# Gated cross-attention, recurrent gates, self-attention and an eight-expert routed feed-forward

A Trainium2 kernel in raw Bass, and a series of changes to it. Each change is traced through the code, then its result is given.

The kernel runs eight cross-attention jobs of kind "A", whose tails step a three-gate recurrent state `cT`, then jobs of kind "X" and "S", and at the end a loop over eight experts. Each engine walks the same `schedule` with its own steps class, and `step` holds a front, mid, back and tail job in one loop of 19 slots. TensorE sums into 2 KiB PSUM banks: `g[0]` and `g[1]` are handed on by `claim`, which waits for the last reader's semaphore, while `p1`, `p2` and `po` serve scores and weighted sums. ScalarE evacuates banks and computes exponentials and tanh gates, VectorE does norms, sums and the state update, and GpSimd does subtractions, powers and the scatter. Counting semaphores attached to the producing instructions order the work across engines.

## The inputs

The reference program's inputs, by name, type and shape:

~~~text
x: float32 [8, 256, 256]
ctx_1024: float32 [8, 256, 256]
g_xattn: float32 [2]
g_ffn: float32 [2]
L0_xattn_Wq: float32 [256, 256]
L0_xattn_bq: float32 [256]
L0_xattn_Wk: float32 [256, 256]
L0_xattn_bk: float32 [256]
L0_xattn_Wv: float32 [256, 256]
L0_xattn_bv: float32 [256]
L0_xattn_Wo: float32 [256, 256]
L0_xattn_bo: float32 [256]
L0_ffn_wf: float32 [256, 256]
L0_ffn_uf: float32 [256, 256]
L0_ffn_bf: float32 [256]
L0_ffn_wi: float32 [256, 256]
L0_ffn_ui: float32 [256, 256]
L0_ffn_bi: float32 [256]
L0_ffn_wc: float32 [256, 256]
L0_ffn_uc: float32 [256, 256]
L0_ffn_bc: float32 [256]
L0_ffn_wo: float32 [256, 256]
L0_ffn_uo: float32 [256, 256]
L0_ffn_bo: float32 [256]
L0_ffn_in_c: float32 [256]
L1_xattn_Wk: float32 [256, 256]
L1_xattn_bk: float32 [256]
L1_xattn_Wv: float32 [256, 256]
L1_xattn_bv: float32 [256]
L1_xattn_Wq: float32 [256, 256]
L1_xattn_bq: float32 [256]
L1_xattn_Wo: float32 [256, 256]
L1_xattn_bo: float32 [256]
L1_ffn_wq: float32 [256, 256]
L1_ffn_bq: float32 [256]
L1_ffn_wk: float32 [256, 256]
L1_ffn_bk: float32 [256]
L1_ffn_wv: float32 [256, 256]
L1_ffn_bv: float32 [256]
L1_ffn_wo: float32 [256, 256]
L1_ffn_bo: float32 [256]
L1_ffn_ln1_g: float32 [256]
L1_ffn_ln1_b: float32 [256]
L1_ffn_ln2_g: float32 [256]
L1_ffn_ln2_b: float32 [256]
L1_ffn_wr: float32 [256, 8]
L1_ffn_w1: float32 [8, 256, 1024]
L1_ffn_b1: float32 [8, 1024]
L1_ffn_w2: float32 [8, 1024, 256]
L1_ffn_b2: float32 [8, 256]
~~~

## The kernel

This version passes the check below. Parts that the changes do not touch are left out, as marked.

~~~python
from contextlib import ExitStack
import concourse.bass as bass
from concourse import mybir
F32 = mybir.dt.float32
BF16 = mybir.dt.bfloat16
F32R = mybir.dt.float32r
U32 = mybir.dt.uint32
ALU = mybir.AluOpType
ACT = mybir.ActivationFunctionType
AX = mybir.AxisListType
P = 128
B, S, D = 8, 256, 256
H, DK = 16, 16
TT = S // P
KT = D // P
NT = B * TT
E, F, C = 8, 1024, 512
FT = F // P
CT = C // P
EPS_LN = 1e-5
EPS_F32 = 1.1920928955078125e-07
SCALE = 0.25
KEEP = 0.8
SLOTS = 6
RUNS = ((0, 3), (3, 2), (5, 1))
KROWS = SLOTS * DK
MROWS = 2
UNITS = 16
RING = 8
(W_Q0, W_K0, W_V0, W_O0, W_F, W_UF, W_I, W_UI, W_C, W_UC, W_OX, W_UO,
 W_Q1, W_K1, W_V1, W_O1, W_QS, W_KS, W_VS, W_OS) = range(20)
(C_Q0, C_K0, C_F, C_I, C_C, C_IN, C_Q1, C_K1, C_QS, C_KS) = range(10)
(R_V0, R_O0, R_OF, R_V1, R_O1, R_VS, R_OS, R_G1, R_B1, R_G2, R_B2, R_E) = range(12)
LAG = 3
SLOTS_OF = UNITS + LAG
AT_QK = (-1, 1)
AT_TAIL_STATS, AT_TAIL_APPLY, AT_LOGITS, AT_GATES, AT_RECUR, AT_XO = 0, 3, 11, (8, 10, 12), 13, 15
AT_TAIL_T = {"A": 6, "S": 10}
AT_MID = (3, 5)
AT_NEXT_SUM, AT_NEXT_STATS, AT_NEXT_VAR, AT_NEXT_APPLY, AT_NEXT_AGAIN = 7, 9, 10, 12, 14
AT_PV = (5, 9, 13, 16)
G_FRONT, G_QK, G_V, G_OUT, G_TAIL, G_GATES, G_XO, G_LOGITS = 1, 0, 0, 1, 1, (0, 1, 0), 1, 1
WEIGHTS = {"A": (W_Q0, W_K0, W_V0, W_O0), "X": (W_Q1, W_K1, W_V1, W_O1), "S": (W_QS, W_KS, W_VS, W_OS)}
COLS = {"A": (C_Q0, C_K0), "X": (C_Q1, C_K1), "S": (C_QS, C_KS)}
ROWS = {"A": (R_V0, R_O0), "X": (R_V1, R_O1), "S": (R_VS, R_OS)}
class Job:
    def __init__(self, n, kind, b, par, order=(0, 1)):
        self.n, self.kind, self.b, self.par = n, kind, b, par
        self.order = order
        self.tail = b if kind == "A" else B + b
        self.load = b if kind == "A" else B + b
def job(n, kind, b, order=(0, 1)):
    return Job(n, kind, b, n % 2, order)
def schedule(eng, steps):
    A = [job(n, "A", n) for n in range(B)]
    steps.alone(A[0], A[1])
    steps.step(-1, A[1], A[0], None, None, A[2])
    steps.step(0, A[2], A[1], A[0], None, A[3])
    with eng.Fori(0, 2) as i:
        for half in range(2):
            k = 2 * i + 1 + half
            if half == 0:
                steps.enter(k, "A", i)
            front, mid, back, prev, nxt = (Job(k + d, "A", k + d, (1 + half + d) % 2) for d in (2, 1, 0, -1, 3))
            steps.step(k, front, mid, back, prev, nxt)
        steps.leave("A")
    steps.left(5, "A", 2)
    steps.step(5, A[7], A[6], A[5], A[4], None)
    steps.step(6, None, A[7], A[6], A[5], None)
    X0 = job(B, "X", 0, (1, 0))
    steps.early(X0)
    steps.step(7, None, None, A[7], A[6], None)
    steps.early_end(X0)
    steps.after(A[7])
    steps.middle()
    X = [X0] + [job(B + b if b < 4 else 5 + 2 * b, "X", b) for b in range(1, B)]
    T = [job(12 + 2 * b if b < 5 else 16 + b, "S", b) for b in range(B)]
    steps.alone(X[0], X[1])
    steps.step(7, X[1], X[0], None, None, X[2])
    steps.step(8, X[2], X[1], X[0], None, X[3])
    steps.step(9, X[3], X[2], X[1], X[0], T[0])
    steps.step(10, T[0], X[3], X[2], X[1], X[4])
# ... lines 83 to 95 left out
    steps.step(20, T[6], T[5], T[4], X[7], T[7])
    steps.step(21, T[7], T[6], T[5], T[4], None)
    steps.step(22, None, T[7], T[6], T[5], None)
    steps.step(23, None, None, T[7], T[6], None)
    steps.after(T[7])
def wait(eng, sem, value):
    if isinstance(value, int) and value <= 0:
        return
    eng.wait_ge(sem, value)
def settle(eng, sem):
    eng.sem_inc(sem, 1)
class Chain:
    def __init__(self, eng, sem, per):
        self.eng, self.sem, self.per = eng, sem, per
        self.base, self.n = 0, 0
    def mark(self, ins):
        ins.then_inc(self.sem, 1)
        self.n += 1
    def wait(self):
        self.eng.wait_ge(self.sem, self.base + self.n)
    def link(self, ins):
        self.mark(ins)
        self.wait()
    def enter(self, name, i):
        self.start = self.base + self.n
        self.base, self.n = self.start + self.per[name] * i, 0
    def leave(self, name):
        assert self.n == self.per[name], (name, self.n)
    def left(self, name, count):
        self.base, self.n = self.start + self.per[name] * count, 0
def flamingo(nc, t):
    ctx = ExitStack()
    with ctx:
        def sb(name, shape, dt=F32):
            return ctx.enter_context(nc.sbuf_tensor("sb_" + name, shape, dt))
        def bank(name):
            return ctx.enter_context(nc.psum_tensor("ps_" + name, [P, 512], F32))
        sems = {}
        def sem(name):
            if name not in sems:
                sems[name] = ctx.enter_context(nc.semaphore(name))
            return sems[name]
# ... lines 138 to 196 left out
        with ExitStack() as attentions:
            def sa(name, shape, dt=F32):
                return attentions.enter_context(nc.sbuf_tensor("sb_" + name, shape, dt))
# ... lines 200 to 222 left out
        g = [bank("g0"), bank("g1")]
        def bk(t_, a):
            return t_[:, :].rearrange("p (a c) -> p a c", a=a)
        parts_dram = nc.dram_tensor("parts_dram", (2, 3 * DK, H * S), BF16, kind="Internal").ap()
        buf_dram = nc.dram_tensor("buf_dram", (E * C, D), F32, kind="Internal").ap()
        meta_dram = nc.dram_tensor("meta_dram", (E * C, 2), F32, kind="Internal").ap()
# ... lines 229 to 232 left out
        class SpSteps:
            def __init__(self, sp):
                self.sp = sp
            def enter(self, k, name, i):
                pass
            def leave(self, name):
                pass
            def left(self, k, name, count):
                pass
            def load_square(self, w0, w1, done):
                wv = t["weights"].rearrange("w (k p) n -> p w k n", p=P)
                self.sp.dma_start(weights[:, w0:w1, :, :], wv[:, w0:w1]).then_inc(done, 16)
            def load_more(self, k):
                sp = self.sp
# ... lines 247 to 262 left out
            def load_context(self, b):
                src = t["ctxT"].rearrange("b (k p) s -> b p k s", p=P)
                self.sp.dma_start(ctxT[:, :, :], src[bass.ds(b, 1)].rearrange("o p k s -> (o p) k s")
                                  ).then_inc(sem("context_in"), 16)
# ... lines 267 to 276 left out
            def stack(self, j, qk=(0, 1)):
# ... lines 278 to 282 left out
                for r, (s, n) in enumerate(RUNS):
                    for q in qk:
# ... lines 285 to 287 left out
                        sp.dma_start((qs, ks)[q][DK * s:DK * (s + n), j.par, :, :].rearrange("p h c -> p (h c)"),
                                     src).then_inc(sem("stacked"), 16)
            def early(self, j):
                pass
            def early_end(self, j):
                self.parts_out(j, 1)
                self.stack(j, (1,))
                self.next_context(j)
# ... lines 296 to 301 left out
            def alone(self, j, nxt):
                self.parts_out(j, 0)
                if j.order[0] == 1:
                    self.stack(j, (0,))
                    return
                self.parts_out(j, 1)
                self.stack(j)
                self.next_context(j)
# ... lines 310 to 325 left out
            def after(self, j):
                pass
            def middle(self):
                pass
# ... lines 330 to 344 left out
            def load_w1(e):
                sp.dma_start(w1f, t["w1"][bass.ds(e, 1)].rearrange("o (k p) f -> p (o k) f", p=P)
                             ).then_inc(sem("w1_in"), 16)
            def load_w2(e):
                sp.dma_start(w2f, t["w2"][bass.ds(e, 1)].rearrange("o (k p) f -> p (o k) f", p=P)
                             ).then_inc(sem("w2_in"), 16)
            slots = buf_dram.rearrange("(e s p) d -> e p s d", e=E, p=P)
            def load_slots(e, par):
                sp.dma_start(br[par], slots[bass.ds(e, 1)].rearrange("o p s d -> (o p) s d")
                             ).then_inc(sem(f"slots_in{par}"), 16)
# ... lines 355 to 391 left out
        class PoolSteps:
            def __init__(self, pool):
                self.pool = pool
                self.chain = Chain(pool, sem("pool_chain"), {"A": 0, "B": 1})
            def enter(self, k, name, i):
                self.chain.enter(name, i)
            def leave(self, name):
                self.chain.leave(name)
            def left(self, k, name, count):
                self.chain.left(name, count)
            def late_constants(self):
# ... lines 403 to 413 left out
                pool.iota(iota[:, :], [[1, E]], base=0, channel_multiplier=0,
                          allow_small_or_imprecise_dtypes=True).then_inc(sem("pool_const"), 1)
                pool.iota(meta[:, :, 0].bitcast(U32), [[0, 2], [P, NT]], base=0, channel_multiplier=1
                          ).then_inc(sem("pool_const"), 1)
# ... lines 418 to 420 left out
            def rstd(self, who, count, kind):
                wait(self.pool, sem(f"{who}_var"), count)
                a, n = (0, 1) if who == "tail" else (1, 2 if kind == "S" else 1)
                self.pool.tensor_tensor(rstd[:, a:a + n, :], ve[:, a:a + n, :], minus_half[:, 0:n, :], ALU.pow
                                        ).then_inc(sem(f"{who}_rstd"), 1)
            def rest(self, j, q):
                wait(self.pool, sem("qk_hi"), 2 * j.n + j.order[q] + 1)
                self.pool.tensor_tensor(full[:, q], full[:, q], parts[:, 0, q], ALU.subtract
                                        ).then_inc(sem("qk_rest"), 1)
            def low(self, j, q):
                wait(self.pool, sem("qk_mid"), 2 * j.n + j.order[q] + 1)
                self.pool.tensor_tensor(parts[:, 2, q], full[:, q], parts[:, 1, q], ALU.subtract
                                        ).then_inc(sem("split"), 1)
            def alone(self, j, nxt):
                self.rstd("front", j.n + 1, j.kind)
                if j.kind == "X":
                    self.rstd("front", nxt.n + 1, nxt.kind)
                for q in range(2):
                    if q == 0 or j.order[0] == 0:
                        self.rest(j, q)
                        self.low(j, q)
                if j.kind == "A":
                    self.rstd("front", nxt.n + 1, nxt.kind)
                    self.late_constants()
            def early(self, j):
                self.rest(j, 1)
            def early_end(self, j):
                self.low(j, 1)
# ... lines 449 to 481 left out
            def after(self, j):
                self.rstd("tail", j.tail + 1, j.kind)
                if j.kind == "S":
                    self.keep(j)
            def middle(self):
                pass
        @block.gpsimd
        def _(pool):
# ... lines 490 to 510 left out
            for e in range(E):
# ... lines 512 to 517 left out
                for s in range(CT):
                    pool.wait_ge(sem("y_ready"), CT * e + s + 1)
                    pool.indirect_dma_start(
                        t["out"], bass.IndirectOffsetOnAxis(meta_sb[:, CT * e + s, 0:1].bitcast(U32), 0),
                        yb[e % 2][:, s, :], None, compute_op=ALU.add).then_inc(sem("y_out"), 16)
                if e + 1 < E:
                    pool.wait_ge(sem("w2_hi"), e + 2)
                    pool.tensor_tensor(w2s[:, 1], w2f, w2s[:, 0].bitcast(F32), ALU.subtract
                                       ).then_inc(sem("w2_split"), 1)
        class ActSteps:
            def __init__(self, act):
                self.act = act
            def enter(self, k, name, i):
                pass
            def leave(self, name):
                pass
            def left(self, k, name, count):
                pass
            def gate_x(self, j):
                wait(self.act, sem("xo_sum"), j.b + 1)
                self.act.activation(xt[:, :, :], xt[:, :, :], ACT.Tanh).then_inc(sem("xo_tanh"), 1)
            def front_T(self, j):
                wait(self.act, sem("front_tr"), j.n + 1)
                wait(self.act, sem("v_mm"), j.n)
                self.act.activation(hT[:, :, :], bk(g[G_FRONT], KT), ACT.Copy).then_inc(sem("front_hT"), 1)
            def qk(self, j, q):
                wait(self.act, sem("qk_mm"), 2 * j.n + j.order[q] + 1)
                wait(self.act, sem("split"), 2 * j.n)
                for m in range(KT):
                    ins = self.act.activation(full[:, q, m, :], bk(g[G_QK], KT)[:, m, :], ACT.Identity,
                                              bias=cols[:, COLS[j.kind][q], m:m + 1])
                ins.then_inc(sem("qk_full"), 1)
            def mid_part(self, j, q):
                wait(self.act, sem("qk_rest"), 2 * j.n + j.order[q] + 1)
                wait(self.act, sem("parts_out"), 32 * j.n)
                self.act.activation(parts[:, 1, q], full[:, q], ACT.Copy).then_inc(sem("qk_mid"), 1)
            def nmax_sb(self, j):
                wait(self.act, sem("nmax_tr"), j.n + 1)
                wait(self.act, sem("nmax_in"), 16 * MROWS * j.n)
                self.act.activation(nmt[:, :], p1[0][0:32, 0:P].bitcast(BF16), ACT.Copy
                                    ).then_inc(sem("nmax_sb"), 1)
            def exp(self, j, u):
                act = self.act
                wait(act, sem("scores2"), UNITS * j.n + u + 1)
                if u % 4 == 0:
                    wait(act, sem("pv"), 4 * j.n + u // 4 - 1)
                act.activation(ring[:, u % RING], bk(p2[u % 2], 2), ACT.Exp, scale=SCALE
                               ).then_inc(sem("exp"), 1)
            def o_out(self, j, q):
                wait(self.act, sem("pv"), 4 * j.n + q + 1)
                wait(self.act, sem("o_tr"), 2 * j.n)
                self.act.activation(os_[:, q, :], po[q % 2][:, 0:S], ACT.Copy).then_inc(sem("o_sb"), 1)
            def oT(self, j):
                wait(self.act, sem("on_tr"), j.n + 1)
                wait(self.act, sem("proj_mm"), j.n)
                self.act.activation(ot[:, :, :], bk(p1[1], KT), ACT.Copy).then_inc(sem("ot_sb"), 1)
            def tail_T(self, j):
                wait(self.act, sem("tail_tr"), j.tail + 1)
                wait(self.act, sem("tail_mm"), j.tail)
                self.act.activation(tT[:, :, :], bk(g[G_TAIL], KT), ACT.Copy).then_inc(sem("tail_hT"), 1)
            def recur(self, j, q):
                wait(self.act, sem("gates_mm"), 3 * j.b + q + 1)
                wait(self.act, sem("c_new"), j.b + 1)
                for m in range(KT):
                    ins = self.act.activation(gact[:, q, m, :], bk(g[G_GATES[q]], KT)[:, m, :], ACT.Tanh,
                                              bias=hcols[:, q, m:m + 1], scale=0.5 if q < 2 else 1.0)
                ins.then_inc(sem("gates"), 1)
            def alone(self, j, nxt):
                if j.kind == "X":
                    self.gate_x(j)
                self.front_T(j)
                if nxt.kind == "X":
                    self.gate_x(nxt)
                for q in range(2):
                    if q == 0 or j.order[0] == 0:
                        self.qk(j, q)
                        self.mid_part(j, q)
            def early(self, j):
                self.qk(j, 1)
            def early_end(self, j):
                self.mid_part(j, 1)
            def step(self, k, front, mid, back, prev, nxt):
                tail = prev if prev and prev.kind != "X" else None
                if front:
                    self.front_T(front)
                if prev:
                    self.oT(prev)
                if front:
                    self.qk(front, 0)
                for u in range(SLOTS_OF):
                    if back and u < UNITS:
                        self.exp(back, u)
                    if front and u == AT_QK[1]:
                        self.qk(front, 1)
                    if front and u in AT_MID:
                        self.mid_part(front, AT_MID.index(u))
                    if tail and u == AT_TAIL_T[tail.kind]:
                        self.tail_T(tail)
                    if tail and tail.kind == "A" and u in AT_GATES:
                        self.recur(tail, AT_GATES.index(u))
                    if nxt and nxt.kind == "X" and u == AT_NEXT_SUM:
                        self.gate_x(nxt)
                    if back and u in AT_PV:
                        self.o_out(back, AT_PV.index(u))
                if mid:
                    self.nmax_sb(mid)
            def after(self, j):
                self.oT(j)
                self.tail_T(j)
                if j.kind == "A":
                    for q in range(3):
                        self.recur(j, q)
            def middle(self):
                pass
        @block.scalar
        def _(act):
            act.wait_ge(ld_cols, 32)
            act.activation(tg[:, :], gates_in[:, :], ACT.Tanh).then_inc(sem("tg_ready"), 1)
            act.wait_ge(sem("hcols"), 1)
            schedule(act, ActSteps(act))
            act.wait_ge(sem("router_shift"), 1)
            act.activation(ex[:, :, :], ex[:, :, :], ACT.Exp).then_inc(sem("router_exp"), 1)
            def slots_T(e, prev):
                for h in range(KT):
                    act.wait_ge(sem("slots_tr"), KT * e + h + 1)
                    if prev:
                        act.wait_ge(sem("up_mm"), FT * e)
                    act.activation(bT[:, 0, h, :], g[h][:, :], ACT.Copy).then_inc(sem("slots_T"), 1)
            def expert(e, par, prev, more):
                for f in range(FT):
                    act.wait_ge(sem("up_mm"), FT * e + f + 1)
                    if prev:
                        act.wait_ge(sem("down_mm"), CT * e)
                    for dst in (hidden_hi, hidden_f):
                        ins = act.activation(dst[:, f, :], [p1, p2][f // 2 % 2][f % 2][:, :], ACT.Relu,
                                             bias=b1c[:, bass.ds(e, 1), f:f + 1].rearrange("p e f -> p (e f)"))
                    ins.then_inc(sem("hidden"), 1)
                if more:
                    slots_T(e + 1, True)
            act.wait_ge(ld_late, 16 * 3)
            act.wait_ge(sem("base"), 4)
            slots_T(0, False)
            expert(0, 0, False, True)
            expert(1, 1, True, True)
            with act.Fori(1, E // 2 - 1) as i:
                for par in range(2):
                    expert(2 * i + par, par, True, True)
            expert(E - 2, 0, True, True)
            expert(E - 1, 1, True, False)
        class DveSteps:
            def __init__(self, dve):
                self.dve = dve
                self.chain = Chain(dve, sem("dve_chain"), {"A": 30, "B": 24})
            def enter(self, k, name, i):
                self.chain.enter(name, i)
            def leave(self, name):
                self.chain.leave(name)
            def left(self, k, name, count):
                self.chain.left(name, count)
            def norm_stats(self, w, src, b):
                dve, chain = self.dve, self.chain
                settle(dve, sem("dve_passed"))
                for i in range(TT):
                    chain.mark(dve.bn_stats(stats[:, w, i, :], src[:, bass.ds(TT * b + i, 1), :].rearrange(
                        "p o d -> p (o d)")))
            def norm_var(self, w, who, again=False):
                dve, chain = self.dve, self.chain
                chain.wait()
# ... lines 686 to 688 left out
                chain.wait()
                ins = dve.tensor_scalar(ve[:, w, :], mv[:, w, :, 1], EPS_LN, None, ALU.add)
                if again:
                    chain.link(ins)
                    chain.link(dve.reciprocal(rec[:, :], ve[:, w, :]))
                    ins = dve.tensor_scalar(ve[:, 2, :], rec[:, :], -EPS_LN, 1.0 + EPS_LN, ALU.mult, ALU.add)
                ins.then_inc(sem(f"{who}_var"), 1)
            def norm_apply(self, w, src, b, dst, ins_b=0):
                for i in range(TT):
                    ins = self.dve.tensor_scalar(dst[:, bass.ds(TT * ins_b + i, 1), :],
                                                 src[:, bass.ds(TT * b + i, 1), :],
                                                 mv[:, w, i, 0:1], rstd[:, w, i:i + 1], ALU.subtract, ALU.mult)
                return ins
            def hi_part(self, j, q):
                wait(self.dve, sem("qk_full"), 2 * j.n + j.order[q] + 1)
                wait(self.dve, sem("split"), 2 * j.n)
                wait(self.dve, sem("parts_out"), 32 * j.n)
                self.dve.tensor_copy(parts[:, 0, q], full[:, q]).then_inc(sem("qk_hi"), 1)
            def early(self, j):
                self.hi_part(j, 1)
                self.v_out(j, G_V)
            def early_end(self, j):
                pass
            def front_start(self, j):
                if j.kind == "X":
                    if isinstance(j.b, int) and j.b == 0:
                        self.dve.wait_ge(sem("cu_ready"), 1)
                    self.dve.tensor_tensor(xt[:, :, :], xo[:, bass.ds(TT * j.b, TT), :], cu[:, :, :], ALU.add
                                           ).then_inc(sem("xo_sum"), 1)
            def front_stats(self, j, k=None):
                dve = self.dve
                if j.kind == "A":
# ... lines 721 to 746 left out
            def tail_src(self, j):
                return x if j.kind == "A" else x4
            def tail_stats(self, j):
                wait(self.dve, sem("residual"), j.n + 1)
                self.norm_stats(0, self.tail_src(j), j.b)
                self.norm_var(0, "tail")
# ... lines 753 to 795 left out
            def residual(self, j):
# ... lines 797 to 806 left out
                else:
                    w = 0 if j.kind == "A" else 1
                    dve.scalar_tensor_tensor(xs, res[:, :, :], tg[:, w:w + 1], xs, ALU.mult, ALU.add
                                             ).then_inc(sem("residual"), 1)
            def recur(self, j):
                dve, chain = self.dve, self.chain
                wait(dve, sem("gates"), 3 * (j.b + 1))
                chain.mark(dve.scalar_tensor_tensor(gact[:, 0], gact[:, 0], 1.0, cT[:, :, :], ALU.add, ALU.mult))
                chain.link(dve.scalar_tensor_tensor(gact[:, 1], gact[:, 1], 1.0, gact[:, 2], ALU.add, ALU.mult))
                chain.link(dve.tensor_tensor(gact[:, 0], gact[:, 0], gact[:, 1], ALU.add))
                dve.tensor_scalar(cT[:, :, :], gact[:, 0], 0.5, None, ALU.mult).then_inc(sem("c_new"), 1)
            def xo_out(self, j):
                wait(self.dve, sem("tail_mm"), j.tail + 1)
                self.dve.tensor_copy(xo[:, bass.ds(TT * j.b, TT), :], bk(g[G_XO], TT)).then_inc(sem("tail_out"), 1)
            def logits(self, j):
                wait(self.dve, sem("tail_mm"), j.tail + 1)
                self.dve.tensor_copy(lg[:, bass.ds(TT * j.b, TT), :],
                                     g[G_LOGITS][:, 0:TT * E].rearrange("p (a e) -> p a e", a=TT)).then_inc(sem("tail_out"), 1)
            def alone(self, j, nxt):
                self.front_start(j)
                self.front_stats(j)
                self.norm_var(1, "front")
                self.front_apply(j)
                if j.kind == "X":
                    self.norm(nxt)
                for q in range(2):
                    if q == 0 or j.order[0] == 0:
                        self.hi_part(j, q)
                if j.kind == "A":
                    self.v_out(j, G_V)
                    self.norm(nxt)
            def norm(self, j):
                self.front_start(j)
                self.front_stats(j)
                self.norm_var(1, "front")
                self.front_apply(j)
# ... lines 843 to 879 left out
            def after(self, j):
                self.residual(j)
                self.tail_stats(j)
                self.tail_apply(j)
                if j.kind == "A":
                    self.recur(j)
                    self.xo_out(j)
                else:
                    self.logits(j)
            def middle(self):
                self.dve.wait_ge(sem("cu_mm"), 1)
                self.dve.tensor_tensor(cu[:, :, :], bk(g[0], TT),
                                       rows[:, R_OF:R_OF + 1, :].to_broadcast([P, TT, D]), ALU.add
                                       ).then_inc(sem("cu_ready"), 1)
        @block.vector
        def _(dve):
# ... lines 896 to 904 left out
            dve.tensor_copy(cT[:, :, :], cols[:, C_IN, :].rearrange("p (k o) -> p k o", o=1
                                                                    ).to_broadcast([P, KT, S])).then_inc(sem("c_new"), 1)
            dve.wait_ge(sem("tg_ready"), 1)
            schedule(dve, steps)
# ... lines 909 to 965 left out
            def gated(e, par, s):
                gate_ = meta_sb[:, bass.ds(CT * e + s, 1), 1:2].rearrange("p o c -> p (o c)")
                dve.tensor_scalar(yb[par][:, s, :], yb[par][:, s, :], gate_, None, ALU.mult
                                  ).then_inc(sem("y_ready"), 1)
            def w1_hi(e):
                dve.wait_ge(sem("w1_in"), 16 * (e + 1))
                dve.tensor_copy(w1s[:, 0], w1f).then_inc(sem("w1_hi"), 1)
            def w1_lo(e):
                dve.wait_ge(sem("w1_hi"), e + 1)
                dve.tensor_tensor(w1s[:, 1], w1f, w1s[:, 0].bitcast(F32), ALU.subtract
                                  ).then_inc(sem("w1_split"), 1)
            def w2_hi(e):
                dve.wait_ge(sem("w2_in"), 16 * (e + 1))
                dve.tensor_copy(w2s[:, 0], w2f).then_inc(sem("w2_hi"), 1)
            def slots_lo(e):
                for k in range(KT):
                    dve.wait_ge(sem("slots_T"), KT * e + k + 1)
                    dve.tensor_tensor(bT[:, 1, k, :], g[k][:, :], bT[:, 0, k, :].bitcast(F32), ALU.subtract
                                      ).then_inc(sem("slots_lo"), 1)
# ... lines 985 to 1024 left out
        class PeSteps:
            def __init__(self, pe):
                self.pe = pe
                self.read = [None, None]
            def enter(self, k, name, i):
                self.read = [(sem("v_sb"), k + 2), None]
            def leave(self, name):
                pass
            def left(self, k, name, count):
                self.read = [(sem("v_sb"), k + 2), None]
            def claim(self, i, reader, value):
                if self.read[i]:
                    wait(self.pe, *self.read[i])
                self.read[i] = (sem(reader), value)
                return g[i]
            def project(self, bank_, w, moving, cols_=None):
                for m in range(KT):
                    for k in range(KT):
# ... lines 1043 to 1045 left out
            def project_rows(self, bank_, w, still):
                for q in range(TT):
                    for k in range(KT):
                        ins = self.pe.matmul(bk(bank_, TT)[:, q, :], still[:, k, P * q:P * (q + 1)],
                                             weights[:, w, k, :], start=k == 0, stop=k == KT - 1)
                return ins
            def transpose_rows(self, bank_, src):
                for q in range(TT):
                    for k in range(KT):
# ... lines 1055 to 1057 left out
            def front_T(self, j):
                wait(self.pe, sem("front_h"), j.n + 1)
                self.transpose_rows(self.claim(G_FRONT, "front_hT", j.n + 1), hN).then_inc(sem("front_tr"), 1)
            def qk(self, j, q):
                pe = self.pe
# ... lines 1063 to 1067 left out
                b_ = self.claim(G_QK, "qk_full", 2 * j.n + j.order[q] + 1)
                self.project(b_, WEIGHTS[j.kind][q], src).then_inc(sem("qk_mm"), 1)
            def v(self, j):
                if isinstance(j.n, int) and j.n == 0:
                    self.pe.wait_ge(ld_vo, 16)
                b_ = self.claim(G_V, "v_sb", j.n + 1)
                src = hT if j.kind == "S" else ctxT
                self.project_rows(b_, WEIGHTS[j.kind][2], src).then_inc(sem("v_mm"), 1)
            def scores1(self, j, u):
                pe = self.pe
# ... lines 1078 to 1081 left out
                for a in range(2):
                    h = 2 * hp + a
                    ins = pe.matmul(bk(p1[u % 2], 2)[:, a, :], qs[0:KROWS, j.par, h, P * q:P * (q + 1)],
                                    ks[0:KROWS, j.par, h, :], start=True, stop=True)
                ins.then_inc(sem("scores1"), 1)
            def scores2(self, j, u):
# ... lines 1088 to 1092 left out
                for a in range(2):
                    h = 2 * hp + a
                    ins = pe.matmul(bk(p2[u % 2], 2)[:, a, :], ks[0:KROWS + MROWS, j.par, h, P * kt:P * (kt + 1)],
                                    qs[0:KROWS + MROWS, j.par, h, :], start=True, stop=True)
                ins.then_inc(sem("scores2"), 1)
            def pv(self, j, q):
# ... lines 1099 to 1103 left out
                for kt in range(TT):
                    for a in range(4):
                        u = 4 * q + 2 * (a // 2) + kt
                        ins = pe.matmul(po[q % 2][32 * a:32 * a + 32, 0:S], vv[:, j.par, kt, 4 * q + a, :],
                                        ring[:, u % RING, a % 2, :], start=kt == 0, stop=kt == TT - 1,
                                        skip_group_check=True)
                ins.then_inc(sem("pv"), 1)
            def nmax_T(self, j):
# ... lines 1112 to 1115 left out
                wait(pe, sem("nmaxb"), j.n + 1)
                b_ = p1[0]
                for q in range(TT):
                    ins = pe.transpose(b_[0:32, 0:P].bitcast(BF16)[:, P * q:P * (q + 1)],
                                       nmaxb[:, q].rearrange("p r h -> p (r h)"), identb[:, :])
                ins.then_inc(sem("nmax_tr"), 1)
            def o_T(self, j):
                pe = self.pe
                wait(pe, sem("o_sb"), 4 * (j.n + 1))
                for q in range(TT):
                    b_ = p2[q]
                    for a in range(4):
                        ins = pe.transpose(b_[:, P * a:P * (a + 1)], os_[:, a, P * q:P * (q + 1)], ident[:, :])
                    ins.then_inc(sem("o_tr"), 1)
            def on_T(self, j):
                wait(self.pe, sem("on"), 2 * (j.n + 1))
                self.transpose_rows(p1[1], on).then_inc(sem("on_tr"), 1)
            def out_proj(self, j):
                wait(self.pe, sem("ot_sb"), j.n + 1)
                self.project_rows(self.claim(G_OUT, "residual", j.n + 1), WEIGHTS[j.kind][3], ot
                                  ).then_inc(sem("proj_mm"), 1)
            def tail_T(self, j):
                if isinstance(j.tail, int) and j.tail == 0:
                    self.pe.wait_ge(ld_gates, 16)
                wait(self.pe, sem("tail_h"), j.tail + 1)
                src = tN if j.kind == "A" else tS
                self.transpose_rows(self.claim(G_TAIL, "tail_hT", j.tail + 1), src).then_inc(sem("tail_tr"), 1)
            def recur(self, j, q):
                pe = self.pe
                if q == 0:
                    wait(pe, sem("tail_hT"), j.tail + 1)
                    wait(pe, sem("c_new"), j.b + 1)
                b_ = self.claim(G_GATES[q], "gates", 3 * j.b + q + 1)
                for m in range(KT):
                    for i, (w, src) in enumerate(((W_F + 2 * q, tT), (W_UF + 2 * q, cT))):
                        for k in range(KT):
                            ins = pe.matmul(bk(b_, KT)[:, m, :], weights[:, w, k, P * m:P * (m + 1)],
                                            src[:, k, :], start=i + k == 0, stop=i + k == 2)
                ins.then_inc(sem("gates_mm"), 1)
            def xo(self, j):
                self.project_rows(self.claim(G_XO, "tail_out", j.tail + 1), W_OX, tT).then_inc(sem("tail_mm"), 1)
            def logits(self, j):
                pe = self.pe
                wait(pe, sem("tail_hT"), j.tail + 1)
                b_ = self.claim(G_LOGITS, "tail_out", j.tail + 1)
                for q in range(TT):
                    for k in range(KT):
                        ins = pe.matmul(b_[:, E * q:E * (q + 1)], tT[:, k, P * q:P * (q + 1)], wr[:, k, :],
                                        start=k == 0, stop=k == KT - 1)
                ins.then_inc(sem("tail_mm"), 1)
            def alone(self, j, nxt):
                self.front_T(j)
                self.qk(j, 0)
                if j.order[0] == 0:
                    self.qk(j, 1)
                    self.v(j)
            def early(self, j):
                self.pe.wait_ge(ld_late, 16 * 3)
                self.qk(j, 1)
                self.v(j)
            def early_end(self, j):
                pass
            def step(self, k, front, mid, back, prev, nxt):
                tail = prev if prev and prev.kind != "X" else None
                if front:
                    self.front_T(front)
# ... lines 1182 to 1187 left out
                for u in range(SLOTS_OF):
                    if back and u < UNITS:
                        self.scores2(back, u)
                    if mid and u >= LAG:
                        self.scores1(mid, u - LAG)
                    if front and u == AT_QK[1]:
                        self.qk(front, 1)
                    if tail and u == AT_TAIL_T[tail.kind]:
                        self.tail_T(tail)
                    if tail and tail.kind == "A" and u in AT_GATES:
                        self.recur(tail, AT_GATES.index(u))
                    if tail and tail.kind == "A" and u == AT_XO:
                        self.xo(tail)
                    if tail and tail.kind == "S" and u == AT_LOGITS:
                        self.logits(tail)
                    if back and u in AT_PV:
                        self.pv(back, AT_PV.index(u))
                if back:
                    self.o_T(back)
                if front:
                    self.v(front)
                    if self.read[1 - G_V]:
                        wait(self.pe, *self.read[1 - G_V])
                        self.read[1 - G_V] = None
                if mid:
                    self.nmax_T(mid)
            def after(self, j):
                self.on_T(j)
                self.out_proj(j)
                self.tail_T(j)
                if j.kind == "A":
                    for q in range(3):
                        self.recur(j, q)
                    self.xo(j)
                else:
                    self.logits(j)
            def middle(self):
                wait(self.pe, sem("c_new"), B + 1)
                self.project_rows(self.claim(0, "cu_ready", 1), W_UO, cT).then_inc(sem("cu_mm"), 1)
        @block.tensor
        def _(pe):
            pe.wait_ge(sem("pool_const"), 2)
            pe.wait_ge(ld_qk, 16)
            steps = PeSteps(pe)
            schedule(pe, steps)
            pe.wait_ge(sem("masks"), 2)
            mk = mask[:, :, :, :].rearrange("p w t e -> p (w t e)")
            for i, still in enumerate((tri, ones)):
                b_ = steps.claim(i, "slots_ready", 1)
                pe.matmul(b_[:, 0:2 * NT * E], still[:, :], mk, start=True, stop=True).then_inc(sem("counts"), 1)
            pe.wait_ge(sem("slots_ready"), 1)
            def slots_T(e, par, prev, loads):
                pe.wait_ge(sem(f"slots_in{par}"), 16 * (loads + 1))
                if prev:
                    pe.wait_ge(sem("slots_lo"), KT * e)
                for k in range(KT):
                    for s in range(CT):
                        ins = pe.transpose(g[k][:, P * s:P * (s + 1)], br[par][:, s, P * k:P * (k + 1)], ident[:, :])
                    ins.then_inc(sem("slots_tr"), 1)
            def expert(e, par, prev, loads, more):
                pe.wait_ge(sem("w1_split"), e + 1)
                pe.wait_ge(sem("slots_lo"), KT * (e + 1))
                passes = ((0, 0), (0, 1), (1, 0))
                for f in range(FT):
                    if prev or f >= 4:
                        pe.wait_ge(sem("hidden"), FT * e + f - 3)
                    for k in range(KT):
                        for i, (a, b) in enumerate(passes):
                            ins = pe.matmul([p1, p2][f // 2 % 2][f % 2][:, :], w1s[:, a, k, P * f:P * (f + 1)],
                                            bT[:, b, k, :], start=k + i == 0, stop=k == KT - 1 and i == 2)
                    ins.then_inc(sem("up_mm"), 1)
                if more:
                    slots_T(e + 1, 1 - par, True, loads + par)
                pe.wait_ge(sem("w2_split"), e + 1)
                for s in range(CT):
                    if prev or s >= 2:
                        pe.wait_ge(sem("y_sum"), CT * e + s - 1)
                    for f in range(FT):
                        if s == 0:
                            pe.wait_ge(sem("hidden_lo"), FT * e + f + 1)
                        for i, (a, b) in enumerate(passes):
                            hidden_ = (hidden_hi, hidden_lo)[a]
                            ins = pe.matmul(po[s % 2][:, 0:D], hidden_[:, f, P * s:P * (s + 1)], w2s[:, b, f, :],
                                            start=f + i == 0, stop=f == FT - 1 and i == 2)
                    ins.then_inc(sem("down_mm"), 1)
            slots_T(0, 0, False, 0)
            expert(0, 0, False, 0, True)
            expert(1, 1, True, 0, True)
            with pe.Fori(1, E // 2 - 1) as i:
                for par in range(2):
                    expert(2 * i + par, par, True, i, True)
            expert(E - 2, 0, True, E // 2 - 1, True)
            expert(E - 1, 1, True, E // 2 - 1, False)
INS = ["x", "ctxT", "weights", "cols", "rows", "gates", "b1", "wr", "w1", "w2", "b2"]
def kernel(x, ctx_1024, g_xattn, g_ffn, **p):
# ... lines 1283 to 1285 left out
    a = {k: np.asarray(v) for k, v in p.items()}
    weights = [a["L0_xattn_Wq"].T, a["L0_xattn_Wk"].T, a["L0_xattn_Wv"].T, a["L0_xattn_Wo"].T]
    for gate in "fic":
        weights += [a[f"L0_ffn_w{gate}"].T, a[f"L0_ffn_u{gate}"].T]
    weights += [a["L0_ffn_wo"].T, a["L0_ffn_uo"].T]
    weights += [a[f"L1_xattn_W{w}"] for w in "qkvo"] + [a[f"L1_ffn_w{w}"] for w in "qkvo"]
    order = np.arange(D).reshape(H // KT, KT, DK).transpose(1, 2, 0).ravel()
    for w in (W_Q0, W_K0, W_Q1, W_K1, W_QS, W_KS):
# ... lines 1294 to 1315 left out
    for name in INS:
        arr = np.ascontiguousarray(given[name])
        arrays[f"in_{name}"] = arr
        t[name] = nc.dram_tensor(f"in_{name}", arr.shape, mybir.dt.from_np(arr.dtype), kind="ExternalInput").ap()
    t["out"] = nc.dram_tensor("out_x", (B * S + C, D), F32, kind="ExternalOutput").ap()
# ... lines 1321 to 1323 left out
~~~

## The check

Each version is built for the chip and then run in the instruction-level simulator with its race detector on. The run must end, and the outputs must be finite and agree with the reference within bounds. A version can fail by a data race (a PSUM bank conflict among them), a semaphore race, a deadlock, NaN or inf, wrong values, a read of memory that it has not written, or a refusal by the build. The simulator fills memory that was never written with NaN and refuses most reads of bytes that still belong to an earlier tile.

## Change 1, to the kernel above

~~~diff
--- before.py
+++ after.py
@@ -34,8 +34,8 @@
 LAG = 3
 SLOTS_OF = UNITS + LAG
 AT_QK = (-1, 1)
-AT_TAIL_STATS, AT_TAIL_APPLY, AT_LOGITS, AT_GATES, AT_RECUR, AT_XO = 0, 3, 11, (8, 10, 12), 13, 15
-AT_TAIL_T = {"A": 6, "S": 10}
+AT_TAIL_STATS, AT_TAIL_APPLY, AT_LOGITS, AT_GATES, AT_RECUR, AT_XO = 0, 3, 13, (8, 10, 12), 13, 15
+AT_TAIL_T = {"A": 6, "S": 11}
 AT_MID = (3, 5)
 AT_NEXT_SUM, AT_NEXT_STATS, AT_NEXT_VAR, AT_NEXT_APPLY, AT_NEXT_AGAIN = 7, 9, 10, 12, 14
 AT_PV = (5, 9, 13, 16)
@@ -575,11 +575,12 @@
                 wait(self.act, sem("tail_tr"), j.tail + 1)
                 wait(self.act, sem("tail_mm"), j.tail)
                 self.act.activation(tT[:, :, :], bk(g[G_TAIL], KT), ACT.Copy).then_inc(sem("tail_hT"), 1)
-            def recur(self, j, q):
+            def recur(self, j, q, b_=None):
+                b_ = b_ or g[G_GATES[q]]
                 wait(self.act, sem("gates_mm"), 3 * j.b + q + 1)
                 wait(self.act, sem("c_new"), j.b + 1)
                 for m in range(KT):
-                    ins = self.act.activation(gact[:, q, m, :], bk(g[G_GATES[q]], KT)[:, m, :], ACT.Tanh,
+                    ins = self.act.activation(gact[:, q, m, :], bk(b_, KT)[:, m, :], ACT.Tanh,
                                               bias=hcols[:, q, m:m + 1], scale=0.5 if q < 2 else 1.0)
                 ins.then_inc(sem("gates"), 1)
             def alone(self, j, nxt):
@@ -625,8 +626,8 @@
                 self.oT(j)
                 self.tail_T(j)
                 if j.kind == "A":
-                    for q in range(3):
-                        self.recur(j, q)
+                    for q, b_ in enumerate((g[0], p1[0], p1[1])):
+                        self.recur(j, q, b_)
             def middle(self):
                 pass
         @block.scalar
@@ -1146,12 +1147,15 @@
                     wait(pe, sem("tail_hT"), j.tail + 1)
                     wait(pe, sem("c_new"), j.b + 1)
                 b_ = self.claim(G_GATES[q], "gates", 3 * j.b + q + 1)
+                self.gate_part(b_, W_F + 2 * q, tT, True, False)
+                self.gate_part(b_, W_UF + 2 * q, cT, False, True).then_inc(sem("gates_mm"), 1)
+            def gate_part(self, b_, w, src, first, last):
                 for m in range(KT):
-                    for i, (w, src) in enumerate(((W_F + 2 * q, tT), (W_UF + 2 * q, cT))):
-                        for k in range(KT):
-                            ins = pe.matmul(bk(b_, KT)[:, m, :], weights[:, w, k, P * m:P * (m + 1)],
-                                            src[:, k, :], start=i + k == 0, stop=i + k == 2)
-                ins.then_inc(sem("gates_mm"), 1)
+                    for k in range(KT):
+                        ins = self.pe.matmul(bk(b_, KT)[:, m, :], weights[:, w, k, P * m:P * (m + 1)], src[:, k, :],
+                                             start=first and k == 0, stop=last and k == KT - 1,
+                                             skip_group_check=True)
+                return ins
             def xo(self, j):
                 self.project_rows(self.claim(G_XO, "tail_out", j.tail + 1), W_OX, tT).then_inc(sem("tail_mm"), 1)
             def logits(self, j):
@@ -1214,12 +1218,19 @@
             def after(self, j):
                 self.on_T(j)
                 self.out_proj(j)
-                self.tail_T(j)
                 if j.kind == "A":
+                    wait(self.pe, sem("c_new"), j.b + 1)
+                    banks = (self.claim(0, "gates", 3 * j.b + 1), p1[0], p1[1])
+                    for q in range(2):
+                        self.gate_part(banks[q], W_UF + 2 * q, cT, True, False)
+                    self.tail_T(j)
+                    self.gate_part(banks[2], W_UF + 4, cT, True, False)
+                    wait(self.pe, sem("tail_hT"), j.tail + 1)
                     for q in range(3):
-                        self.recur(j, q)
+                        self.gate_part(banks[q], W_F + 2 * q, tT, False, True).then_inc(sem("gates_mm"), 1)
                     self.xo(j)
                 else:
+                    self.tail_T(j)
                     self.logits(j)
             def middle(self):
                 wait(self.pe, sem("c_new"), B + 1)
~~~

The change moves the "S" tail's `tail_T` and `logits` to later slots, splits each gate's matmuls into two `gate_part` passes, and in `after` issues two of the `cT` passes before `tail_T` and the third after it, into `g[0]`, `p1[0]` and `p1[1]`. Two things are to be checked: whether earlier readers of `p1[0]` and `p1[1]` have finished, and whether each half's first-pass sum is still added to by the second pass.

For `A[7]`, `on_T` is the last writer of `p1[1]` and `nmax_T` of `p1[0]`; ScalarE reads them in `oT` and `nmax_sb`. `out_proj` waits `ot_sb` for 8, which `oT` raises. ScalarE's queue is strict FIFO and `nmax_sb` was issued earlier, at the end of step 6, so both reads precede the new writes. The first place holds.

For the sums, `gate_part` sets `start=first and k == 0`, and `KT` is 2, so a first pass sets `start` twice in one bank: at m=0, k=0 and at m=1, k=0. The PSUM page of the Trainium skill says that `first_mm` clears the written bits of the whole 2 KiB bank in the quadrants written, not only of its own columns. The `m == 1` start therefore clears the bits of columns 0 to 255, whose data was already summed. In the second pass, m=0, k=0 has no `start`, finds those bits clear and overwrites; k=1 then adds.

So half 0 loses its first pass: the `cT` product in `after`, and the `tT` product in every `recur`. The tanh gates, `cT`, `cu` and the output are wrong.

Verdict: it gives wrong values.

Result: the version gave wrong values.

~~~text
output 0 (8, 256, 256): relative error 4.388e-01 (under 2e-2 is asked for); farthest at (6, 99, 63): 2.4201924800872803 for 0.4248514771461487
~~~

## Change 2, to the kernel above

~~~diff
--- before.py
+++ after.py
@@ -1146,12 +1146,15 @@
                     wait(pe, sem("tail_hT"), j.tail + 1)
                     wait(pe, sem("c_new"), j.b + 1)
                 b_ = self.claim(G_GATES[q], "gates", 3 * j.b + q + 1)
+                self.gate_part(b_, W_F + 2 * q, tT, True, False)
+                self.gate_part(b_, W_UF + 2 * q, cT, False, True).then_inc(sem("gates_mm"), 1)
+            def gate_part(self, b_, w, src, first, last):
                 for m in range(KT):
-                    for i, (w, src) in enumerate(((W_F + 2 * q, tT), (W_UF + 2 * q, cT))):
-                        for k in range(KT):
-                            ins = pe.matmul(bk(b_, KT)[:, m, :], weights[:, w, k, P * m:P * (m + 1)],
-                                            src[:, k, :], start=i + k == 0, stop=i + k == 2)
-                ins.then_inc(sem("gates_mm"), 1)
+                    for k in range(KT):
+                        ins = self.pe.matmul(bk(b_, KT)[:, m, :], weights[:, w, k, P * m:P * (m + 1)], src[:, k, :],
+                                             start=first and m + k == 0, stop=last and m + k == 2 * KT - 2,
+                                             skip_group_check=True)
+                return ins
             def xo(self, j):
                 self.project_rows(self.claim(G_XO, "tail_out", j.tail + 1), W_OX, tT).then_inc(sem("tail_mm"), 1)
             def logits(self, j):
~~~

The change splits each gate's matmuls in `recur` into two `gate_part` passes over both halves of the bank, with `start` only on the first matmul and `stop` only on the last. Two things are to be checked: whether the `m == 1` half begins from its own product rather than old bank contents, and whether `gates_mm` rises only after both passes have finished in both halves.

`bk(b_, KT)` splits a bank of 512 fp32 columns into two halves of 256. With `KT` equal to 2, the first pass issues (m, k) as (0,0), (0,1), (1,0), (1,1), and `start=first and m + k == 0` is true only at (0,0). By the PSUM page of the Trainium skill, that matmul clears the written bits of the whole bank in all four quadrants, since it writes 128 partitions. At (1,0) the bits of columns 256 to 511 are clear, so the product overwrites, and (1,1) adds. The `cT` pass has `first` False, so its four matmuls add in both halves. Old contents enter neither half.

`gate_part` returns the instruction of (1,1), and only the second call carries `.then_inc(sem("gates_mm"), 1)`. That is the eighth matmul of the gate. Matmuls complete in program order on TensorE, so the count rises after all eight. It rises once per gate, which is what ScalarE awaits with `3 * j.b + q + 1`. The bank's next `claim` waits on `gates`.

Verdict: it passes the check.

Result: the version passed the check.

## Change 3, on top of change 2

~~~diff
--- before.py
+++ after.py
@@ -575,11 +575,12 @@
                 wait(self.act, sem("tail_tr"), j.tail + 1)
                 wait(self.act, sem("tail_mm"), j.tail)
                 self.act.activation(tT[:, :, :], bk(g[G_TAIL], KT), ACT.Copy).then_inc(sem("tail_hT"), 1)
-            def recur(self, j, q):
+            def recur(self, j, q, b_=None):
+                b_ = b_ or g[G_GATES[q]]
                 wait(self.act, sem("gates_mm"), 3 * j.b + q + 1)
                 wait(self.act, sem("c_new"), j.b + 1)
                 for m in range(KT):
-                    ins = self.act.activation(gact[:, q, m, :], bk(g[G_GATES[q]], KT)[:, m, :], ACT.Tanh,
+                    ins = self.act.activation(gact[:, q, m, :], bk(b_, KT)[:, m, :], ACT.Tanh,
                                               bias=hcols[:, q, m:m + 1], scale=0.5 if q < 2 else 1.0)
                 ins.then_inc(sem("gates"), 1)
             def alone(self, j, nxt):
@@ -625,8 +626,8 @@
                 self.oT(j)
                 self.tail_T(j)
                 if j.kind == "A":
-                    for q in range(3):
-                        self.recur(j, q)
+                    for q, b_ in enumerate((g[0], p1[0], p1[1])):
+                        self.recur(j, q, b_)
             def middle(self):
                 pass
         @block.scalar
@@ -1217,12 +1218,19 @@
             def after(self, j):
                 self.on_T(j)
                 self.out_proj(j)
-                self.tail_T(j)
                 if j.kind == "A":
+                    wait(self.pe, sem("c_new"), j.b + 1)
+                    banks = (self.claim(0, "gates", 3 * j.b + 1), p1[0], p1[1])
+                    for q in range(2):
+                        self.gate_part(banks[q], W_UF + 2 * q, cT, True, False)
+                    self.tail_T(j)
+                    self.gate_part(banks[2], W_UF + 4, cT, True, False)
+                    wait(self.pe, sem("tail_hT"), j.tail + 1)
                     for q in range(3):
-                        self.recur(j, q)
+                        self.gate_part(banks[q], W_F + 2 * q, tT, False, True).then_inc(sem("gates_mm"), 1)
                     self.xo(j)
                 else:
+                    self.tail_T(j)
                     self.logits(j)
             def middle(self):
                 wait(self.pe, sem("c_new"), B + 1)
~~~

In `after`, the change issues the gates' `cT` passes before and around `tail_T`, gives the three gates `g[0]`, `p1[0]` and `p1[1]`, and passes those banks to the ScalarE `recur`. Two things are to be checked: whether `p1[0]` and `p1[1]` are free of other readers and writers until `gates` rises, and whether each partial sum survives in its bank until its `tT` pass adds to it.

`after` runs this branch for `A[7]`. The last writers of `p1[0]` and `p1[1]` are `nmax_T` and `on_T`, earlier in TensorE's order; their readers are ScalarE's `nmax_sb` and `oT`. `out_proj` waits `ot_sb` for 8, raised by `oT`, which follows `nmax_sb` on a strict FIFO queue. The next writer, `scores1` of the first "X" job, comes after `middle`, which waits `c_new` for `B + 1`, 9. One increment is the initial copy; the ninth comes from VectorE's `recur` after `gates` reaches 24. The banks are free throughout.

`claim(0, "gates", 3 * j.b + 1)` first waits for `gates` 21, set by `A[6]`'s third gate. Each `cT` pass starts only at `m + k == 0` and leaves the bits of all 512 columns set. `tail_T` and `xo` write `g[1]`, so the three sums stay untouched, and the `tT` passes, without `start`, add to them.

`gates_mm` reaches 22, 23 and 24 in the order `g[0]`, `p1[0]`, `p1[1]`, which ScalarE's `enumerate` repeats. VectorE overwrites `cT` only after all three reads.

Verdict: it passes the check.

Result: the version passed the check.
